# DLRM tower: bilinear pair interactions of 40 embeddings, then an MLP

A Trainium2 kernel in raw Bass, and a series of changes to it. Each change is traced through the code, then its result is given.

The kernel gathers 40 embedding tables as 20 two-table blocks, forms bilinear products for all table pairs in 200 steps, and feeds the sums with the dense features through a three-layer MLP. Pool gathers `rows`, PE transposes them into `t_ps`, and ACT and DVE split values into high and low F32R parts; SP's DMAs copy both parts of the embeddings into `x_dup` and the low weight parts into `w_st`, whose high parts ACT writes. Each step runs four matmuls into one of three `v_ps` slots, DVE multiplies by `x_t` into `prod`, and PE sums pairs of steps into `z_ps` with selector matmuls, at most 32 steps to a chunk. Every engine but Pool walks the same step loop, with block and chunk preparation placed by `block_prep_at` and `chunk_prep_at`. Counting semaphores such as `v_done`, `prod_done`, `x_copied` and `transposed` order reads, writes and slot reuse between engines.

## The inputs

The reference program's inputs, by name, type and shape:

~~~text
dense_ctx: float32 [512, 16]
ids: int32 [512, 40]
tbl_0: float32 [1000, 64]
tbl_1: float32 [1250, 64]
tbl_2: float32 [1250, 64]
tbl_3: float32 [1250, 64]
tbl_4: float32 [125000, 64]
tbl_5: float32 [1000, 64]
tbl_6: float32 [125000, 64]
tbl_7: float32 [125000, 64]
tbl_8: float32 [1000, 64]
tbl_9: float32 [1250, 64]
tbl_10: float32 [1000, 64]
tbl_11: float32 [1000, 64]
tbl_12: float32 [1000, 64]
tbl_13: float32 [1250, 64]
tbl_14: float32 [1250, 64]
tbl_15: float32 [12500, 64]
tbl_16: float32 [1250, 64]
tbl_17: float32 [12500, 64]
tbl_18: float32 [12500, 64]
tbl_19: float32 [1000, 64]
tbl_20: float32 [1000, 64]
tbl_21: float32 [12500, 64]
tbl_22: float32 [1250, 64]
tbl_23: float32 [1000, 64]
tbl_24: float32 [1250, 64]
tbl_25: float32 [1000, 64]
tbl_26: float32 [12500, 64]
tbl_27: float32 [1000, 64]
tbl_28: float32 [1250, 64]
tbl_29: float32 [12500, 64]
tbl_30: float32 [12500, 64]
tbl_31: float32 [1250, 64]
tbl_32: float32 [1250, 64]
tbl_33: float32 [1000, 64]
tbl_34: float32 [1000, 64]
tbl_35: float32 [1000, 64]
tbl_36: float32 [1250, 64]
tbl_37: float32 [1250, 64]
tbl_38: float32 [1000, 64]
tbl_39: float32 [1250, 64]
W_top1: float32 [796, 512]
b_top1: float32 [512]
W_top2: float32 [512, 256]
b_top2: float32 [256]
W_top3: float32 [256, 1]
L0_rec_param: float32 [64, 780, 64]
~~~

## The kernel

This version passes the check below.

~~~python
from contextlib import ExitStack
import concourse.bass as bass
from concourse import mybir
P = 128
BATCH = 512
TABLES = 40
EMB = 64
DENSE = 16
HID1 = 512
HID2 = 256
BLOCKS = TABLES // 2
ROWBLKS = BATCH // P
QUAD = 32
F32 = mybir.dt.float32
F32R = mybir.dt.float32r
I32 = mybir.dt.int32
ALU = mybir.AluOpType
ACT = mybir.ActivationFunctionType
def plan_steps():
    steps, ends = [], []
    for m in range(BLOCKS):
        steps += [("cross", m, j) for j in range(m)]
        if m % 2:
            steps.append(("diag", m - 1, m))
        ends.append(len(steps))
    return steps, ends
def tile_pairs():
    tiles = []
    for kind, m, j in plan_steps()[0]:
        if kind == "cross":
            tiles += [((2 * j, c), (2 * j + 1, c)) for c in (2 * m, 2 * m + 1)]
        else:
            tiles += [((2 * k, 2 * k + 1), None) for k in (m, j)]
    return tiles
STEPS, BLOCK_END = plan_steps()
NSTEPS = len(STEPS)
CHUNK = 5
CHUNKS = NSTEPS // CHUNK
BATCH_STEPS = 2
ZTILES = 2 * P // QUAD * QUAD // 4
ZSTEPS = ZTILES // 2
ZCHUNKS = -(-NSTEPS // ZSTEPS)
DENSE_ROW = 8
def z_row(tile, odd):
    chunk, at = divmod(tile, ZTILES)
    return chunk * P + (at % 4) * QUAD + 2 * (at // 4) + odd
RAW_SLOTS = 2
W_SLOTS = 3
X_SLOTS = 3
V_SLOTS = 3
PROD_SLOTS = 6
BLOCK_LEAD = 8
ROW_SLOTS = 4
def block_prep_at():
    at = {0: [0, 1]}
    for m in range(1, BLOCKS - 1):
        at.setdefault(max(BLOCK_END[m - 1], BLOCK_END[m] - BLOCK_LEAD), []).append(m + 1)
    return at
def chunk_prep_at():
    at = {0: [0, 1]}
    for k in range(2, CHUNKS):
        at.setdefault(CHUNK * (k - 2) + 1, []).append(k)
    return at
def dlrm_tower(nc, dense_t, ids, tables, weights, w1, b1, w2, b2, w3, ident_in, out):
    assert NSTEPS % CHUNK == 0 and NSTEPS % BATCH_STEPS == 0
    prep_block, prep_chunk = block_prep_at(), chunk_prep_at()
    K1 = ZCHUNKS
    K2 = HID1 // P
    K3 = HID2 // P
    SPLIT_MLP_AT = 2 * NSTEPS // 3
    SPLIT_MLP_EVERY = 5
    with ExitStack() as ctx:
        def sb(name, shape, dt):
            return ctx.enter_context(nc.sbuf_tensor(name, shape, dt))
        def sem(name):
            return ctx.enter_context(nc.semaphore(name))
        ident = sb("ident", [P, P + 2 * QUAD], F32)
        selector = sb("selector", [P, 2 * QUAD], F32)
        ids_sb = sb("ids_sb", [P, ROWBLKS, TABLES], I32)
        rows = sb("rows", [P, ROW_SLOTS, ROWBLKS, 2, EMB], F32)
        x_t = sb("x_t", [P, BLOCKS, BATCH], F32)
        x_split = sb("x_split", [P, 2, 2, BATCH], F32R)
        x_dup = sb("x_dup", [P, X_SLOTS, 2, 2, BATCH], F32R)
        raw = sb("raw", [P, RAW_SLOTS, CHUNK * P], F32)
        w_high = sb("w_high", [P, 2, CHUNK * P], F32R)
        w_low = sb("w_low", [P, 2, CHUNK * P], F32R)
        w_st = sb("w_st", [P, W_SLOTS, 2, CHUNK * P], F32R)
        prod = sb("prod", [P, PROD_SLOTS, 2, BATCH], F32)
        z_high = sb("z_high", [P, K1, BATCH], F32R)
        z_low = sb("z_low", [P, K1, BATCH], F32R)
        w3_sb = sb("w3_sb", [P, K3], F32)
        b1_sb = sb("b1_sb", [P, K2], F32)
        b2_sb = sb("b2_sb", [P, K3], F32)
        dense_sb = sb("dense_sb", [DENSE, BATCH], F32)
        w1_raw = sb("w1_raw", [P, HID1], F32)
        w1_high = sb("w1_high", [P, K1, HID1], F32R)
        w1_low = sb("w1_low", [P, K1, HID1], F32R)
        w2_raw = sb("w2_raw", [P, HID2], F32)
        w2_high = sb("w2_high", [P, K2, HID2], F32R)
        w2_low = sb("w2_low", [P, K2, HID2], F32R)
        h1 = prod[:, 0:2, :, :].rearrange("p a b n -> p (a b) n")
        h1_high = x_dup[:, 0, :, :, :].rearrange("p a b n -> p (a b) n")
        h1_low = x_dup[:, 1, :, :, :].rearrange("p a b n -> p (a b) n")
        h2 = prod[:, 4, :, :]
        y_sb = prod[0:1, 5, 0, :]
        v_ps = ctx.enter_context(nc.psum_tensor("v_ps", [P, V_SLOTS, 2, BATCH], F32))
        z_ps = ctx.enter_context(nc.psum_tensor("z_ps", [P, BATCH], F32))
        t_ps = ctx.enter_context(nc.psum_tensor("t_ps", [P, BATCH], F32))
        h1_ps = v_ps[:, 0:2, :, :].rearrange("p a b n -> p (a b) n")
        h2_ps = v_ps[:, 2, :, :]
        y_ps = t_ps[0:1, :]
        consts_loaded = sem("consts_loaded")
        ids_loaded = sem("ids_loaded")
        mlp_loaded = sem("mlp_loaded")
        w1_loaded = sem("w1_loaded")
        w2_loaded = sem("w2_loaded")
        gathered = [sem(f"gathered{m}") for m in range(BLOCKS)]
        transposed = sem("transposed")
        x_copied = sem("x_copied")
        x_low_done = sem("x_low_done")
        x_dup_moved = [sem(f"x_dup_moved{i}") for i in range(X_SLOTS)]
        raw_loaded = [sem(f"raw_loaded{i}") for i in range(RAW_SLOTS)]
        w_high_done = sem("w_high_done")
        w_st_high = sem("w_st_high")
        w_low_done = sem("w_low_done")
        w_low_moved = [sem(f"w_low_moved{i}") for i in range(W_SLOTS)]
        v_done = sem("v_done")
        prod_done = sem("prod_done")
        reduced = sem("reduced")
        z_high_done = sem("z_high_done")
        z_low_done = sem("z_low_done")
        w1_high_done = sem("w1_high_done")
        w1_low_done = sem("w1_low_done")
        w2_high_done = sem("w2_high_done")
        w2_low_done = sem("w2_low_done")
        h1_summed = sem("h1_summed")
        h1_done = sem("h1_done")
        h1_high_done = sem("h1_high_done")
        h1_low_done = sem("h1_low_done")
        h2_summed = sem("h2_summed")
        h2_done = sem("h2_done")
        y_summed = sem("y_summed")
        y_done = sem("y_done")
        y_stored = sem("y_stored")
        block = ctx.enter_context(nc.Block())
        def selector_at(tile):
            first = QUAD - 1 - 2 * (tile % ZTILES // 4)
            return selector[:, first:first + QUAD]
        def blocks_before(t):
            return sum(len(v) for at, v in prep_block.items() if at <= t)
        @block.sync
        def _(sp):
            sp.dma_start(ids_sb[:, :, :], ids.rearrange("(k p) c -> p k c", p=P)).then_inc(ids_loaded, 16)
            sp.dma_start(ident[:, :], ident_in[:, 0:P + 2 * QUAD]).then_inc(consts_loaded, 16)
            sp.dma_start(selector[:, :], ident_in[:, P + 2 * QUAD:]).then_inc(consts_loaded, 16)
            sp.dma_start(dense_sb[:, :], dense_t).then_inc(consts_loaded, 16)
            def load_raw(k):
                if k >= RAW_SLOTS:
                    sp.wait_ge(w_high_done, k - RAW_SLOTS + 1)
                    sp.wait_ge(w_st_high, 2 * (k - RAW_SLOTS + 1))
                    sp.wait_ge(w_low_done, k - RAW_SLOTS + 1)
                sp.dma_start(raw[:, k % RAW_SLOTS, :], weights[:, k * CHUNK * P:(k + 1) * CHUNK * P]) \
                    .then_inc(raw_loaded[k % RAW_SLOTS], 16)
            def move_low(k):
                sp.wait_ge(w_low_done, k + 1)
                if k >= W_SLOTS:
                    sp.wait_ge(v_done, CHUNK * (k - W_SLOTS + 1))
                sp.dma_start(w_st[EMB:P, k % W_SLOTS, 0, :].bitcast(F32), w_low[0:EMB, k % 2, :].bitcast(F32)) \
                    .then_inc(w_low_moved[k % W_SLOTS], 16)
                sp.dma_start(w_st[0:EMB, k % W_SLOTS, 1, :].bitcast(F32), w_low[EMB:P, k % 2, :].bitcast(F32)) \
                    .then_inc(w_low_moved[k % W_SLOTS], 16)
            def duplicate(m):
                sp.wait_ge(x_copied, 2 * (m + 1))
                sp.wait_ge(x_low_done, m + 1)
                if m >= X_SLOTS:
                    sp.wait_ge(v_done, BLOCK_END[(m - X_SLOTS) | 1])
                for half in range(2):
                    for table in range(2):
                        sp.dma_start(x_dup[half * EMB:(half + 1) * EMB, m % X_SLOTS, table, :, :].bitcast(F32),
                                     x_split[table * EMB:(table + 1) * EMB, m % 2, :, :].bitcast(F32)) \
                            .then_inc(x_dup_moved[m % X_SLOTS], 16)
            for k in range(RAW_SLOTS):
                load_raw(k)
            for t in range(NSTEPS):
                for k in prep_chunk.get(t, []):
                    move_low(k)
                    if k + 1 >= RAW_SLOTS and k + 1 < CHUNKS:
                        load_raw(k + 1)
                for m in prep_block.get(t, []):
                    duplicate(m)
                if t == CHUNK:
                    sp.dma_start(b1_sb[:, :], b1).then_inc(mlp_loaded, 16)
                    sp.dma_start(b2_sb[:, :], b2).then_inc(mlp_loaded, 16)
                    sp.dma_start(w3_sb[:, :], w3).then_inc(mlp_loaded, 16)
            sp.wait_ge(y_done, 1)
            sp.dma_start(out, y_sb).then_inc(y_stored, 16)
            sp.wait_ge(y_stored, 16)
        @block.gpsimd
        def _(pool):
            def split_mlp_weights():
                for k in range(K1):
                    if k >= 1:
                        pool.wait_ge(w1_low_done, k)
                    nc.gpsimd.dma_start(w1_raw[:, :], w1[k * P:(k + 1) * P, :]).then_inc(w1_loaded, 16)
                    pool.wait_ge(w1_high_done, k + 1)
                    nc.gpsimd.tensor_tensor(w1_low[:, k, :], w1_raw[:, :], w1_high[:, k, :],
                                            ALU.subtract).then_inc(w1_low_done, 1)
                for k in range(K2):
                    if k >= 1:
                        pool.wait_ge(w2_low_done, k)
                    nc.gpsimd.dma_start(w2_raw[:, :], w2[k * P:(k + 1) * P, :]).then_inc(w2_loaded, 16)
                    pool.wait_ge(w2_high_done, k + 1)
                    nc.gpsimd.tensor_tensor(w2_low[:, k, :], w2_raw[:, :], w2_high[:, k, :],
                                            ALU.subtract).then_inc(w2_low_done, 1)
            pool.wait_ge(ids_loaded, 16)
            for c in range(TABLES):
                m = c // 2
                if c % 2 == 0 and m >= ROW_SLOTS:
                    pool.wait_ge(transposed, m - ROW_SLOTS + 1)
                for k in range(ROWBLKS):
                    pool.indirect_dma_start(
                        rows[:, m % ROW_SLOTS, k, c % 2, :], None, tables[c],
                        bass.IndirectOffsetOnAxis(ap=ids_sb[:, k, c:c + 1], axis=0),
                    ).then_inc(gathered[m], 16)
            split_mlp_weights()
        @block.scalar
        def _(act):
            def split_chunk(k):
                act.wait_ge(raw_loaded[k % RAW_SLOTS], 16 * (k // RAW_SLOTS + 1))
                if k >= 2:
                    act.wait_ge(w_low_done, k - 1)
                nc.scalar.activation(w_high[:, k % 2, :], raw[:, k % RAW_SLOTS, :], ACT.Copy) \
                    .then_inc(w_high_done, 1)
                if k >= W_SLOTS:
                    act.wait_ge(v_done, CHUNK * (k - W_SLOTS + 1))
                for tile in range(2):
                    half = slice(tile * EMB, (tile + 1) * EMB)
                    nc.scalar.activation(w_st[half, k % W_SLOTS, tile, :], raw[half, k % RAW_SLOTS, :],
                                         ACT.Copy).then_inc(w_st_high, 1)
            def copy_block(m):
                act.wait_ge(transposed, m + 1)
                nc.scalar.activation(x_t[:, m, :], t_ps[:, :], ACT.Copy).then_inc(x_copied, 1)
                if m >= 2:
                    act.wait_ge(x_dup_moved[(m - 2) % X_SLOTS], 64 * ((m - 2) // X_SLOTS + 1))
                    act.wait_ge(x_low_done, m - 1)
                nc.scalar.activation(x_split[:, m % 2, 0, :], t_ps[:, :], ACT.Copy).then_inc(x_copied, 1)
            def z_chunk(n):
                act.wait_ge(reduced, min((n + 1) * ZSTEPS, NSTEPS) // BATCH_STEPS)
                nc.scalar.activation(z_high[:, n, :], z_ps[:, :], ACT.Copy).then_inc(z_high_done, 1)
            for t in range(NSTEPS):
                for k in prep_chunk.get(t, []):
                    split_chunk(k)
                for m in prep_block.get(t, []):
                    copy_block(m)
                if t >= ZSTEPS + 4 and (t - 4) % ZSTEPS == 0:
                    z_chunk((t - 4) // ZSTEPS - 1)
                k, rest = divmod(t - SPLIT_MLP_AT, SPLIT_MLP_EVERY)
                if rest == 0 and 0 <= k < K1:
                    act.wait_ge(w1_loaded, 16 * (k + 1))
                    nc.scalar.activation(w1_high[:, k, :], w1_raw[:, :], ACT.Copy).then_inc(w1_high_done, 1)
                k -= K1
                if rest == 0 and 0 <= k < K2:
                    act.wait_ge(w2_loaded, 16 * (k + 1))
                    nc.scalar.activation(w2_high[:, k, :], w2_raw[:, :], ACT.Copy).then_inc(w2_high_done, 1)
            z_chunk(ZCHUNKS - 1)
            act.wait_ge(mlp_loaded, 48)
            for i in range(K2):
                act.wait_ge(h1_summed, i + 1)
                nc.scalar.activation(h1[:, i, :], h1_ps[:, i, :], ACT.Relu, bias=b1_sb[:, i:i + 1]) \
                    .then_inc(h1_done, 1)
                nc.scalar.activation(h1_high[:, i, :], h1_ps[:, i, :], ACT.Relu, bias=b1_sb[:, i:i + 1]) \
                    .then_inc(h1_high_done, 1)
            for i in range(K3):
                act.wait_ge(h2_summed, i + 1)
                nc.scalar.activation(h2[:, i, :], h2_ps[:, i, :], ACT.Relu, bias=b2_sb[:, i:i + 1]) \
                    .then_inc(h2_done, 1)
            act.wait_ge(y_summed, 1)
            nc.scalar.activation(y_sb, y_ps, ACT.Copy).then_inc(y_done, 1)
        @block.vector
        def _(dve):
            def low_chunk(k):
                dve.wait_ge(w_high_done, k + 1)
                if k >= 2:
                    dve.wait_ge(w_low_moved[(k - 2) % W_SLOTS], 32 * ((k - 2) // W_SLOTS + 1))
                nc.vector.tensor_tensor(w_low[:, k % 2, :], raw[:, k % RAW_SLOTS, :], w_high[:, k % 2, :],
                                        ALU.subtract).then_inc(w_low_done, 1)
            def low_block(m):
                dve.wait_ge(x_copied, 2 * (m + 1))
                if m >= 2:
                    dve.wait_ge(x_dup_moved[(m - 2) % X_SLOTS], 64 * ((m - 2) // X_SLOTS + 1))
                nc.vector.tensor_tensor(x_split[:, m % 2, 1, :], x_t[:, m, :], x_split[:, m % 2, 0, :],
                                        ALU.subtract).then_inc(x_low_done, 1)
            def z_chunk(n):
                dve.wait_ge(z_high_done, n + 1)
                nc.vector.tensor_tensor(z_low[:, n, :], z_ps[:, :], z_high[:, n, :], ALU.subtract) \
                    .then_inc(z_low_done, 1)
            def multiply(t):
                kind, m, j = STEPS[t]
                dve.wait_ge(v_done, t + 1)
                if t >= PROD_SLOTS:
                    dve.wait_ge(reduced, (t - PROD_SLOTS) // BATCH_STEPS + 1)
                if kind == "cross":
                    x = x_t[:, j, :].unsqueeze(1).to_broadcast([P, 2, BATCH])
                else:
                    x = x_t[:, m:m + 2, :]
                nc.vector.tensor_tensor(prod[:, t % PROD_SLOTS, :, :], v_ps[:, t % V_SLOTS, :, :], x,
                                        ALU.mult).then_inc(prod_done, 1)
            for t in range(NSTEPS):
                for k in prep_chunk.get(t, []):
                    low_chunk(k)
                for m in prep_block.get(t, []):
                    low_block(m)
                if t >= ZSTEPS + 4 and (t - 4) % ZSTEPS == 0:
                    z_chunk((t - 4) // ZSTEPS - 1)
                multiply(t)
            z_chunk(ZCHUNKS - 1)
            for i in range(K2):
                dve.wait_ge(h1_done, i + 1)
                dve.wait_ge(h1_high_done, i + 1)
                nc.vector.tensor_tensor(h1_low[:, i, :], h1[:, i, :], h1_high[:, i, :], ALU.subtract) \
                    .then_inc(h1_low_done, 1)
        @block.tensor
        def _(pe):
            def transpose_block(m):
                pe.wait_ge(gathered[m], 16 * 2 * ROWBLKS)
                if m >= 1:
                    pe.wait_ge(x_copied, 2 * m)
                for k in range(ROWBLKS):
                    last = nc.tensor.transpose(
                        t_ps[:, k * P:(k + 1) * P],
                        rows[:, m % ROW_SLOTS, k, :, :].rearrange("p c e -> p (c e)"),
                        ident[:, QUAD:QUAD + P])
                last.then_inc(transposed, 1)
            def bilinear(t):
                kind, m, j = STEPS[t]
                k, at = divmod(t, CHUNK)
                if at == 0:
                    pe.wait_ge(w_st_high, 2 * (k + 1))
                    pe.wait_ge(w_low_moved[k % W_SLOTS], 32 * (k // W_SLOTS + 1))
                newest = max(m, j)
                pe.wait_ge(x_dup_moved[newest % X_SLOTS], 64 * (newest // X_SLOTS + 1))
                if t >= V_SLOTS:
                    pe.wait_ge(prod_done, t - V_SLOTS + 1)
                for tile in range(2):
                    blk, table = (m, tile) if kind == "cross" else ((m, j)[tile], 1)
                    for part in range(2):
                        last = nc.tensor.matmul(
                            v_ps[:, t % V_SLOTS, tile, :],
                            w_st[:, k % W_SLOTS, tile, at * P:(at + 1) * P],
                            x_dup[:, blk % X_SLOTS, table, part, :],
                            start=(part == 0), stop=(part == 1))
                last.then_inc(v_done, 1)
            def reduce_batch(n):
                t0 = n * BATCH_STEPS
                chunk = t0 // ZSTEPS
                pe.wait_ge(prod_done, t0 + BATCH_STEPS)
                if t0 % ZSTEPS == 0 and chunk >= 1:
                    pe.wait_ge(z_high_done, chunk)
                    pe.wait_ge(z_low_done, chunk)
                last_of_chunk = t0 % ZSTEPS == ZSTEPS - BATCH_STEPS or t0 == NSTEPS - BATCH_STEPS
                for i in range(2 * BATCH_STEPS):
                    step, tile = t0 + i // 2, 2 * t0 + i
                    quad = tile % 4
                    ends = last_of_chunk and not (quad == 0 and t0 == NSTEPS - BATCH_STEPS)
                    last = nc.tensor.matmul(z_ps[quad * QUAD:(quad + 1) * QUAD, :], selector_at(tile),
                                            prod[:, step % PROD_SLOTS, i % 2, :],
                                            start=(t0 % ZSTEPS == 0), stop=ends)
                if t0 == NSTEPS - BATCH_STEPS:
                    last = nc.tensor.matmul(z_ps[0:QUAD, :],
                                            ident[0:DENSE, QUAD - DENSE_ROW:2 * QUAD - DENSE_ROW],
                                            dense_sb[:, :], start=False, stop=True)
                last.then_inc(reduced, 1)
            pe.wait_ge(consts_loaded, 48)
            for t in range(NSTEPS):
                for m in prep_block.get(t, []):
                    transpose_block(m)
                bilinear(t)
                if t >= V_SLOTS and (t - V_SLOTS) % BATCH_STEPS == BATCH_STEPS - 1:
                    reduce_batch((t - V_SLOTS) // BATCH_STEPS)
            for n in range((NSTEPS - 1 - V_SLOTS - BATCH_STEPS + 1) // BATCH_STEPS + 1, NSTEPS // BATCH_STEPS):
                reduce_batch(n)
            def layer(out_ps, w_hi, w_lo, in_hi, in_lo, chunks, in_ready, summed):
                for n in range(chunks):
                    if in_ready is not None:
                        in_ready(n)
                    for p, (w, x) in enumerate(((w_hi, in_hi), (w_lo, in_hi), (w_hi, in_lo))):
                        last = nc.tensor.matmul(out_ps, w(n), x(n), start=(n == 0 and p == 0),
                                                stop=(n == chunks - 1 and p == 2))
                last.then_inc(summed, 1)
            pe.wait_ge(prod_done, NSTEPS)
            pe.wait_ge(w1_high_done, K1)
            pe.wait_ge(w1_low_done, K1)
            def z_ready(n):
                pe.wait_ge(z_high_done, n + 1)
                pe.wait_ge(z_low_done, n + 1)
            def h1_ready(n):
                pe.wait_ge(h1_high_done, n + 1)
                pe.wait_ge(h1_low_done, n + 1)
            for i in range(K2):
                cols = slice(i * P, (i + 1) * P)
                layer(h1_ps[:, i, :], lambda n: w1_high[:, n, cols], lambda n: w1_low[:, n, cols],
                      lambda n: z_high[:, n, :], lambda n: z_low[:, n, :], K1, z_ready if i == 0 else None,
                      h1_summed)
            pe.wait_ge(w2_high_done, K2)
            pe.wait_ge(w2_low_done, K2)
            for i in range(K3):
                cols = slice(i * P, (i + 1) * P)
                layer(h2_ps[:, i, :], lambda n: w2_high[:, n, cols], lambda n: w2_low[:, n, cols],
                      lambda n: h1_high[:, n, :], lambda n: h1_low[:, n, :], K2, h1_ready if i == 0 else None,
                      h2_summed)
            pe.wait_ge(mlp_loaded, 48)
            pe.wait_ge(x_copied, 2 * BLOCKS)
            for n in range(K3):
                pe.wait_ge(h2_done, n + 1)
                last = nc.tensor.matmul(y_ps, w3_sb[:, n:n + 1], h2[:, n, :], start=(n == 0),
                                        stop=(n == K3 - 1))
            last.then_inc(y_summed, 1)
def kernel(**inputs):
    import numpy as np
    import concourse.bacc as bacc
    from concourse.bass_utils import run_bass_kernel_spmd
    pair_of = {}
    for r in range(TABLES - 1):
        for c in range(r + 1, TABLES):
            pair_of[(r, c)] = len(pair_of)
    tiles = tile_pairs()
    param = np.asarray(inputs["L0_rec_param"])
    npairs = param.shape[1]
    order = np.array([[npairs if rc is None else pair_of[rc] for rc in t] for t in tiles])
    padded = np.concatenate([param, np.zeros((EMB, 1, EMB), param.dtype)], axis=1)
    weights = padded[:, order.reshape(NSTEPS, 2, 2), :]
    weights = np.ascontiguousarray(weights.transpose(2, 0, 1, 3, 4).reshape(P, NSTEPS * P))
    w_top1 = np.asarray(inputs["W_top1"])
    w1 = np.zeros((ZCHUNKS * P, HID1), w_top1.dtype)
    for t, pairs in enumerate(tiles):
        for odd, rc in enumerate(pairs):
            if rc is not None:
                w1[z_row(t, odd)] = w_top1[pair_of[rc]]
    dense_at = (ZCHUNKS - 1) * P + DENSE_ROW
    w1[dense_at:dense_at + DENSE] = w_top1[npairs:]
    consts = np.zeros((P, P + 4 * QUAD), np.float32)
    consts[:, QUAD:QUAD + P] = np.eye(P, dtype=np.float32)
    consts[0:EMB, P + 2 * QUAD + QUAD - 1] = 1.0
    consts[EMB:P, P + 2 * QUAD + QUAD] = 1.0
    arrays = {
        "dense_t": np.ascontiguousarray(np.asarray(inputs["dense_ctx"]).T),
        "ids": np.ascontiguousarray(inputs["ids"]),
        "weights": weights,
        "w1": w1,
        "b1": np.ascontiguousarray(np.asarray(inputs["b_top1"]).reshape(-1, P).T),
        "w2": np.ascontiguousarray(inputs["W_top2"]),
        "b2": np.ascontiguousarray(np.asarray(inputs["b_top2"]).reshape(-1, P).T),
        "w3": np.ascontiguousarray(np.asarray(inputs["W_top3"]).reshape(-1, P).T),
        "consts": consts,
    }
    for c in range(TABLES):
        arrays[f"tbl_{c}"] = np.ascontiguousarray(inputs[f"tbl_{c}"])
    nc = bacc.Bacc("TRN2", target_bir_lowering=False, num_devices=1)
    dram = {name: nc.dram_tensor(name, a.shape, mybir.dt.from_np(a.dtype), kind="ExternalInput").ap()
            for name, a in arrays.items()}
    y = nc.dram_tensor("y", (1, BATCH), F32, kind="ExternalOutput").ap()
    dlrm_tower(nc, dram["dense_t"], dram["ids"], [dram[f"tbl_{c}"] for c in range(TABLES)], dram["weights"],
               dram["w1"], dram["b1"], dram["w2"], dram["b2"], dram["w3"], dram["consts"], y)
    result = run_bass_kernel_spmd(nc, [arrays], core_ids=[0])
    return result.results[0]["y"].reshape(BATCH, 1)
~~~

## The check

Each version is built for the chip and then run in the instruction-level simulator with its race detector on. The run must end, and the outputs must be finite and agree with the reference within bounds. A version can fail by a data race (a PSUM bank conflict among them), a semaphore race, a deadlock, NaN or inf, wrong values, a read of memory that it has not written, or a refusal by the build. The simulator fills memory that was never written with NaN and refuses most reads of bytes that still belong to an earlier tile.

## Change 1, to the kernel above

~~~diff
--- before.py
+++ after.py
@@ -49,12 +49,12 @@
 X_SLOTS = 3
 V_SLOTS = 3
 PROD_SLOTS = 6
-BLOCK_LEAD = 8
-ROW_SLOTS = 4
+ROW_SLOTS = 3
 def block_prep_at():
     at = {0: [0, 1]}
     for m in range(1, BLOCKS - 1):
-        at.setdefault(max(BLOCK_END[m - 1], BLOCK_END[m] - BLOCK_LEAD), []).append(m + 1)
+        lead = 0 if m <= 6 else 6
+        at.setdefault(BLOCK_END[m] - lead, []).append(m + 1)
     return at
 def chunk_prep_at():
     at = {0: [0, 1]}
@@ -67,8 +67,7 @@
     K1 = ZCHUNKS
     K2 = HID1 // P
     K3 = HID2 // P
-    SPLIT_MLP_AT = 2 * NSTEPS // 3
-    SPLIT_MLP_EVERY = 5
+    SPLIT_W1_AT = NSTEPS // 2
     with ExitStack() as ctx:
         def sb(name, shape, dt):
             return ctx.enter_context(nc.sbuf_tensor(name, shape, dt))
@@ -112,7 +111,7 @@
         consts_loaded = sem("consts_loaded")
         ids_loaded = sem("ids_loaded")
         mlp_loaded = sem("mlp_loaded")
-        w1_loaded = sem("w1_loaded")
+        w1_loaded = [sem(f"w1_loaded{i}") for i in range(2)]
         w2_loaded = sem("w2_loaded")
         gathered = [sem(f"gathered{m}") for m in range(BLOCKS)]
         transposed = sem("transposed")
@@ -165,9 +164,9 @@
                 sp.wait_ge(w_low_done, k + 1)
                 if k >= W_SLOTS:
                     sp.wait_ge(v_done, CHUNK * (k - W_SLOTS + 1))
-                sp.dma_start(w_st[EMB:P, k % W_SLOTS, 0, :].bitcast(F32), w_low[0:EMB, k % 2, :].bitcast(F32)) \
+                sp.dma_start(w_st[EMB:P, k % W_SLOTS, 0, :], w_low[0:EMB, k % 2, :]) \
                     .then_inc(w_low_moved[k % W_SLOTS], 16)
-                sp.dma_start(w_st[0:EMB, k % W_SLOTS, 1, :].bitcast(F32), w_low[EMB:P, k % 2, :].bitcast(F32)) \
+                sp.dma_start(w_st[0:EMB, k % W_SLOTS, 1, :], w_low[EMB:P, k % 2, :]) \
                     .then_inc(w_low_moved[k % W_SLOTS], 16)
             def duplicate(m):
                 sp.wait_ge(x_copied, 2 * (m + 1))
@@ -176,8 +175,8 @@
                     sp.wait_ge(v_done, BLOCK_END[(m - X_SLOTS) | 1])
                 for half in range(2):
                     for table in range(2):
-                        sp.dma_start(x_dup[half * EMB:(half + 1) * EMB, m % X_SLOTS, table, :, :].bitcast(F32),
-                                     x_split[table * EMB:(table + 1) * EMB, m % 2, :, :].bitcast(F32)) \
+                        sp.dma_start(x_dup[half * EMB:(half + 1) * EMB, m % X_SLOTS, table, :, :],
+                                     x_split[table * EMB:(table + 1) * EMB, m % 2, :, :]) \
                             .then_inc(x_dup_moved[m % X_SLOTS], 16)
             for k in range(RAW_SLOTS):
                 load_raw(k)
@@ -192,6 +191,18 @@
                     sp.dma_start(b1_sb[:, :], b1).then_inc(mlp_loaded, 16)
                     sp.dma_start(b2_sb[:, :], b2).then_inc(mlp_loaded, 16)
                     sp.dma_start(w3_sb[:, :], w3).then_inc(mlp_loaded, 16)
+                k = t - SPLIT_W1_AT
+                if 0 <= k < K1:
+                    if k >= 1:
+                        sp.wait_ge(w1_high_done, k)
+                        sp.wait_ge(w1_low_done, k)
+                    sp.dma_start(w1_raw[:, :], w1[k * P:(k + 1) * P, :]).then_inc(w1_loaded[k % 2], 16)
+                k -= K1
+                if 0 <= k < K2:
+                    if k >= 1:
+                        sp.wait_ge(w2_high_done, k)
+                        sp.wait_ge(w2_low_done, k)
+                    sp.dma_start(w2_raw[:, :], w2[k * P:(k + 1) * P, :]).then_inc(w2_loaded, 16)
             sp.wait_ge(y_done, 1)
             sp.dma_start(out, y_sb).then_inc(y_stored, 16)
             sp.wait_ge(y_stored, 16)
@@ -199,16 +210,11 @@
         def _(pool):
             def split_mlp_weights():
                 for k in range(K1):
-                    if k >= 1:
-                        pool.wait_ge(w1_low_done, k)
-                    nc.gpsimd.dma_start(w1_raw[:, :], w1[k * P:(k + 1) * P, :]).then_inc(w1_loaded, 16)
+                    pool.wait_ge(w1_loaded[k % 2], 16 * (k // 2 + 1))
                     pool.wait_ge(w1_high_done, k + 1)
                     nc.gpsimd.tensor_tensor(w1_low[:, k, :], w1_raw[:, :], w1_high[:, k, :],
                                             ALU.subtract).then_inc(w1_low_done, 1)
                 for k in range(K2):
-                    if k >= 1:
-                        pool.wait_ge(w2_low_done, k)
-                    nc.gpsimd.dma_start(w2_raw[:, :], w2[k * P:(k + 1) * P, :]).then_inc(w2_loaded, 16)
                     pool.wait_ge(w2_high_done, k + 1)
                     nc.gpsimd.tensor_tensor(w2_low[:, k, :], w2_raw[:, :], w2_high[:, k, :],
                                             ALU.subtract).then_inc(w2_low_done, 1)
@@ -222,7 +228,8 @@
                         rows[:, m % ROW_SLOTS, k, c % 2, :], None, tables[c],
                         bass.IndirectOffsetOnAxis(ap=ids_sb[:, k, c:c + 1], axis=0),
                     ).then_inc(gathered[m], 16)
-            split_mlp_weights()
+                if c == TABLES - 5:
+                    split_mlp_weights()
         @block.scalar
         def _(act):
             def split_chunk(k):
@@ -254,12 +261,12 @@
                     copy_block(m)
                 if t >= ZSTEPS + 4 and (t - 4) % ZSTEPS == 0:
                     z_chunk((t - 4) // ZSTEPS - 1)
-                k, rest = divmod(t - SPLIT_MLP_AT, SPLIT_MLP_EVERY)
-                if rest == 0 and 0 <= k < K1:
-                    act.wait_ge(w1_loaded, 16 * (k + 1))
+                k = t - SPLIT_W1_AT
+                if 0 <= k < K1:
+                    act.wait_ge(w1_loaded[k % 2], 16 * (k // 2 + 1))
                     nc.scalar.activation(w1_high[:, k, :], w1_raw[:, :], ACT.Copy).then_inc(w1_high_done, 1)
                 k -= K1
-                if rest == 0 and 0 <= k < K2:
+                if 0 <= k < K2:
                     act.wait_ge(w2_loaded, 16 * (k + 1))
                     nc.scalar.activation(w2_high[:, k, :], w2_raw[:, :], ACT.Copy).then_inc(w2_high_done, 1)
             z_chunk(ZCHUNKS - 1)
~~~

The change cuts `rows` to three slots, shifts block preparation, moves the MLP weight loads to SP with `split_mlp_weights` called amid the gathers, and drops `bitcast(F32)` from SP's on-chip copies. Two things are to be checked: whether Pool can reach `split_mlp_weights` without needing work queued behind SP's `w1_low_done` waits, and whether SP's queue accepts the `w_st` and `x_dup` copies with both sides F32R.

`split_mlp_weights()` follows the gathers of table 35 (`c == TABLES - 5`), so blocks 0 to 17 come first. Block 17 waits for `transposed` at 17 - 3 + 1 = 15, met once PE has transposed block 14 at step `BLOCK_END[13]` - 6 = 92. SP's first wait on `w1_low_done` stands at step 101, one past `SPLIT_W1_AT` = 100. Steps 0 to 91 use chunks up to 18, moved at SP's step 81, and blocks up to 13, duplicated at step 78. Pool reaches the call.

`move_low` issues `sp.dma_start(w_st[EMB:P, k % W_SLOTS, 0, :], w_low[0:EMB, k % 2, :])`, and both tensors are declared `F32R`. The Trainium skill's page "DMA: Bandwidth & Descriptors" states that a float32r source is read as float32, so a float32r destination always casts, and that casting DMAs belong to GpSimd's software path alone. SP uses the hardware path.

`duplicate` has the same fault in its `x_dup` copies. At `t` = 0 the loop emits `move_low(0)` before `duplicate(0)`, so the build stops at the `w_st` copy.

Verdict: the build refuses it.

Result: the version was refused by the build.

~~~text
ValueError: only gpsimd can initiate dmas that cast (dtypes that differ, or float32r to float32r), but attempted to cast in_=AP(tensor=SBTensorHandle(name='w_low', shape=VecI64([128, 2, 640]), dtype=dt.float32r, base_partition=0, manual_sbuf_range=None, manual_base_name=None, donated_from=None), offset=0, ap=[[1280, 64], [1, 640]], const_val=None, runtime_checks=(), dep_tracking_offset=None) to out=AP(tensor=SBTensorHandle(name='w_st', shape=VecI64([128, 3, 2, 640]), dtype=dt.float32r, base_partition=0, manual_sbuf_range=None, manual_base_name=None, donated_from=None), offset=245760, ap=[[3840, 64], [1, 640]], const_val=None, runtime_checks=(), dep_tracking_offset=None)
  line 469, in kernel: dlrm_tower(nc, dram["dense_t"], dram["ids"], [dram[f"tbl_{c}"] for c in range(TABLES)], dram["weights"],
  line 150, in dlrm_tower: @block.sync
[cut]
~~~

## Change 2, to the kernel above

~~~diff
--- before.py
+++ after.py
@@ -357,14 +357,15 @@
                 if t0 % ZSTEPS == 0 and chunk >= 1:
                     pe.wait_ge(z_high_done, chunk)
                     pe.wait_ge(z_low_done, chunk)
-                last_of_chunk = t0 % ZSTEPS == ZSTEPS - BATCH_STEPS or t0 == NSTEPS - BATCH_STEPS
+                tiles = min(ZTILES, 2 * NSTEPS - chunk * ZTILES)
                 for i in range(2 * BATCH_STEPS):
                     step, tile = t0 + i // 2, 2 * t0 + i
                     quad = tile % 4
-                    ends = last_of_chunk and not (quad == 0 and t0 == NSTEPS - BATCH_STEPS)
+                    at = tile % ZTILES
+                    dense_follows = quad == 0 and chunk == ZCHUNKS - 1
                     last = nc.tensor.matmul(z_ps[quad * QUAD:(quad + 1) * QUAD, :], selector_at(tile),
                                             prod[:, step % PROD_SLOTS, i % 2, :],
-                                            start=(t0 % ZSTEPS == 0), stop=ends)
+                                            start=(at < 4), stop=(at >= tiles - 4 and not dense_follows))
                 if t0 == NSTEPS - BATCH_STEPS:
                     last = nc.tensor.matmul(z_ps[0:QUAD, :],
                                             ident[0:DENSE, QUAD - DENSE_ROW:2 * QUAD - DENSE_ROW],
~~~

The change computes the `start` and `stop` flags of the `z_ps` matmuls in `reduce_batch` from each tile's position in its chunk instead of from `t0`. Two things are to be checked: whether `at < 4` sets `start` on exactly the first matmul of each quadrant in every chunk, and whether `stop` falls on each quadrant's last matmul, with quadrant 0 of the final chunk left open for `dense_sb`.

`t0` is even, so a batch covers tiles 2·`t0` to 2·`t0` + 3, starting at a multiple of 4, and `quad` equals `i`. `ZTILES` is 64, also a multiple of 4, so no batch straddles two chunks and `at` rises from 0 in issue order within each chunk. The tiles with `at < 4` are one per quadrant, each the first that its 32 partitions of `z_ps` receive in the chunk. `start` therefore clears the written bits of each bank-and-quadrant region once per chunk, and the quadrants' groups stay independent.

There are 400 tiles. For chunks 0 to 5 `tiles` is 64, so `stop` falls on `at` 60 to 63, one per quadrant. For chunk 6 it is min(64, 400 - 384) = 16, so the candidates are `at` 12 to 15, tiles 396 to 399, issued at `t0` = 198. `dense_follows` holds there for `quad` 0 alone, which suppresses only `at` 12. The `dense_sb` matmul onto `z_ps[0:QUAD, :]` follows with `start=False, stop=True` and closes that group.

Verdict: it passes the check.

Result: the version passed the check.

## Change 3, to the kernel above

~~~diff
--- before.py
+++ after.py
@@ -54,7 +54,8 @@
 def block_prep_at():
     at = {0: [0, 1]}
     for m in range(1, BLOCKS - 1):
-        at.setdefault(max(BLOCK_END[m - 1], BLOCK_END[m] - BLOCK_LEAD), []).append(m + 1)
+        lead = 0 if m <= 6 else 6
+        at.setdefault(BLOCK_END[m] - lead, []).append(m + 1)
     return at
 def chunk_prep_at():
     at = {0: [0, 1]}
@@ -67,8 +68,7 @@
     K1 = ZCHUNKS
     K2 = HID1 // P
     K3 = HID2 // P
-    SPLIT_MLP_AT = 2 * NSTEPS // 3
-    SPLIT_MLP_EVERY = 5
+    SPLIT_W1_AT = NSTEPS // 2
     with ExitStack() as ctx:
         def sb(name, shape, dt):
             return ctx.enter_context(nc.sbuf_tensor(name, shape, dt))
@@ -112,7 +112,7 @@
         consts_loaded = sem("consts_loaded")
         ids_loaded = sem("ids_loaded")
         mlp_loaded = sem("mlp_loaded")
-        w1_loaded = sem("w1_loaded")
+        w1_loaded = [sem(f"w1_loaded{i}") for i in range(2)]
         w2_loaded = sem("w2_loaded")
         gathered = [sem(f"gathered{m}") for m in range(BLOCKS)]
         transposed = sem("transposed")
@@ -192,6 +192,18 @@
                     sp.dma_start(b1_sb[:, :], b1).then_inc(mlp_loaded, 16)
                     sp.dma_start(b2_sb[:, :], b2).then_inc(mlp_loaded, 16)
                     sp.dma_start(w3_sb[:, :], w3).then_inc(mlp_loaded, 16)
+                k = t - SPLIT_W1_AT
+                if 0 <= k < K1:
+                    if k >= 1:
+                        sp.wait_ge(w1_high_done, k)
+                        sp.wait_ge(w1_low_done, k)
+                    sp.dma_start(w1_raw[:, :], w1[k * P:(k + 1) * P, :]).then_inc(w1_loaded[k % 2], 16)
+                k -= K1
+                if 0 <= k < K2:
+                    if k >= 1:
+                        sp.wait_ge(w2_high_done, k)
+                        sp.wait_ge(w2_low_done, k)
+                    sp.dma_start(w2_raw[:, :], w2[k * P:(k + 1) * P, :]).then_inc(w2_loaded, 16)
             sp.wait_ge(y_done, 1)
             sp.dma_start(out, y_sb).then_inc(y_stored, 16)
             sp.wait_ge(y_stored, 16)
@@ -199,16 +211,11 @@
         def _(pool):
             def split_mlp_weights():
                 for k in range(K1):
-                    if k >= 1:
-                        pool.wait_ge(w1_low_done, k)
-                    nc.gpsimd.dma_start(w1_raw[:, :], w1[k * P:(k + 1) * P, :]).then_inc(w1_loaded, 16)
+                    pool.wait_ge(w1_loaded[k % 2], 16 * (k // 2 + 1))
                     pool.wait_ge(w1_high_done, k + 1)
                     nc.gpsimd.tensor_tensor(w1_low[:, k, :], w1_raw[:, :], w1_high[:, k, :],
                                             ALU.subtract).then_inc(w1_low_done, 1)
                 for k in range(K2):
-                    if k >= 1:
-                        pool.wait_ge(w2_low_done, k)
-                    nc.gpsimd.dma_start(w2_raw[:, :], w2[k * P:(k + 1) * P, :]).then_inc(w2_loaded, 16)
                     pool.wait_ge(w2_high_done, k + 1)
                     nc.gpsimd.tensor_tensor(w2_low[:, k, :], w2_raw[:, :], w2_high[:, k, :],
                                             ALU.subtract).then_inc(w2_low_done, 1)
@@ -222,7 +229,8 @@
                         rows[:, m % ROW_SLOTS, k, c % 2, :], None, tables[c],
                         bass.IndirectOffsetOnAxis(ap=ids_sb[:, k, c:c + 1], axis=0),
                     ).then_inc(gathered[m], 16)
-            split_mlp_weights()
+                if c == TABLES - 5:
+                    split_mlp_weights()
         @block.scalar
         def _(act):
             def split_chunk(k):
@@ -254,12 +262,12 @@
                     copy_block(m)
                 if t >= ZSTEPS + 4 and (t - 4) % ZSTEPS == 0:
                     z_chunk((t - 4) // ZSTEPS - 1)
-                k, rest = divmod(t - SPLIT_MLP_AT, SPLIT_MLP_EVERY)
-                if rest == 0 and 0 <= k < K1:
-                    act.wait_ge(w1_loaded, 16 * (k + 1))
+                k = t - SPLIT_W1_AT
+                if 0 <= k < K1:
+                    act.wait_ge(w1_loaded[k % 2], 16 * (k // 2 + 1))
                     nc.scalar.activation(w1_high[:, k, :], w1_raw[:, :], ACT.Copy).then_inc(w1_high_done, 1)
                 k -= K1
-                if rest == 0 and 0 <= k < K2:
+                if 0 <= k < K2:
                     act.wait_ge(w2_loaded, 16 * (k + 1))
                     nc.scalar.activation(w2_high[:, k, :], w2_raw[:, :], ACT.Copy).then_inc(w2_high_done, 1)
             z_chunk(ZCHUNKS - 1)
~~~

The change reschedules block preparation, moves the `w1_raw` and `w2_raw` loads from Pool to SP, and runs `split_mlp_weights` before the last four tables are gathered. Two things are to be checked: whether the waits among SP, ACT and Pool on `w1_loaded`, `w1_high_done` and `w1_low_done` form no cycle with the gathers, and whether `w2_high_done` alone orders Pool's read of `w2_raw` after its load.

SP loads `w1_raw` at steps 100 to 106 and `w2_raw` at 107 to 110, and ACT makes the high parts at the same steps. From step 101 SP waits on `w1_low_done`, which needs Pool inside `split_mlp_weights`. Ahead of that call lie blocks 0 to 17. Block 17 waits for `transposed` at 17 - 4 + 1 = 14, and PE transposes block 13 at step 84 - 6 = 78. Load `k` waits only for passes up to `k - 1`. In every SP step the chunk moves and `duplicate` precede these waits, so raw chunk 23 is requested at step 101 for ACT's step 106. Block 15, also due at 106, was gathered before the call. Blocks 18 and 19 are first needed at steps 156 and 174, past the last pass. Block `m + 1` is still prepared no later than step `BLOCK_END[m]`, where it is first read, and no wait needs work of a later step, so there is no cycle.

ACT waits for `w2_loaded` at 16·(`k` + 1) before the activation that increments `w2_high_done`, so Pool's wait for `k + 1` implies a landed load. SP reloads only after both `w2_high_done` and `w2_low_done` reach `k`, so one load is in flight and Pool's read is finished before the overwrite.

Verdict: it passes the check.

Result: the version passed the check.

## Change 4, to the kernel above

~~~diff
--- before.py
+++ after.py
@@ -54,7 +54,8 @@
 def block_prep_at():
     at = {0: [0, 1]}
     for m in range(1, BLOCKS - 1):
-        at.setdefault(max(BLOCK_END[m - 1], BLOCK_END[m] - BLOCK_LEAD), []).append(m + 1)
+        lead = 0 if m <= 6 else 6
+        at.setdefault(BLOCK_END[m] - lead, []).append(m + 1)
     return at
 def chunk_prep_at():
     at = {0: [0, 1]}
~~~

The change makes `block_prep_at` prepare block `m + 1` at `BLOCK_END[m]` for `m` up to 6, and six steps earlier than `BLOCK_END[m]` for later blocks. Two things are to be checked: whether each block is prepared on every engine no later than the first `bilinear` step that reads its `x_dup` slot, and whether the `v_done` wait in `duplicate` can be met by steps not needing that block.

Block `m + 1` is first read at step `BLOCK_END[m]`, its cross step with `j` = 0. The new keys put blocks 2 to 7 at steps 2, 4, 8, 12, 18 and 24, exactly those steps, and block 8 at 26 for its first use at 32, on to block 19 at 174 for 180. The keys still ascend, so the block-numbered counts in `transposed`, `x_copied` and `x_low_done` keep their meaning. SP, ACT, DVE and PE each handle `prep_block` at the top of step `t`, before `bilinear(t)` or `multiply(t)`, and `bilinear` waits on `x_dup_moved` of its newest block. Preparation is in time on all four.

`duplicate(m)` waits for `v_done` at `BLOCK_END[(m - X_SLOTS) | 1]`, which is `BLOCK_END[m - 2]` for odd `m` and `BLOCK_END[m - 3]` for even. Those steps use blocks up to `m - 2`. Block 3 at step 4 waits for 2, block 7 at 24 for 18, block 9 at 34 for 32, block 19 at 174 for 162. Chunk `k` is moved at SP's step 5`k` - 9 (chunks 0 and 1 at step 0), so the weights those steps need are already issued, and the wait is met without block `m`. Pool's last gather wait needs block 15, now transposed at step 106, ahead of ACT's first `w1_loaded` wait at step 133.

Verdict: it passes the check.

Result: the version passed the check.
